# Transformer layer: latent attention, shared expert and top-6 routed experts

A Trainium2 kernel in raw Bass, and a series of changes to it. Each change is traced through the code, then its result is given.

`token_pipeline` takes 8192 tokens as 64 tiles of 128, and `experts_and_norm` then runs 64 experts. Every engine has its own program over the same iterations: in iteration i the stages work on tiles i + 2 to i - 6, with unrolled iterations at both ends and an `eng.Fori` loop between them. PSUM holds six single banks (`b2` to `b7`) and `score_ps`, whose two banks `s0` and `s1` are used in turn for scores, probability transposes, `xf` transposes and ranks. Only semaphores order the engines: `Count.at(t, k)` gives the value reached after k increments for tile t, it is 0 for an integer tile below 0, and it is capped at the total for integer tiles. Reuse of a bank or an SBUF buffer is held back by waits on its last reader.

## The inputs

The reference program's inputs, by name, type and shape:

~~~text
L0_attn_h_t: float32 [4, 2048, 512]
L0_attn_Wc: float32 [512, 128]
L0_attn_bc: float32 [128]
L0_attn_Wcq: float32 [128, 512]
L0_attn_bcq: float32 [512]
L0_attn_Wqr: float32 [128, 256]
L0_attn_bqr: float32 [256]
L0_attn_Wckv: float32 [512, 128]
L0_attn_bckv: float32 [128]
L0_attn_Wck: float32 [128, 512]
L0_attn_bck: float32 [512]
L0_attn_Wkr: float32 [512, 256]
L0_attn_bkr: float32 [256]
L0_attn_Wv: float32 [128, 512]
L0_attn_bv: float32 [512]
L0_attn_Wo: float32 [512, 512]
L0_attn_bo: float32 [512]
L0_ffn_gate_w: float32 [64, 512]
L0_ffn_gate_up_proj: float32 [64, 512, 384]
L0_ffn_down_proj: float32 [64, 192, 512]
L0_ffn_shared_gate_w: float32 [384, 512]
L0_ffn_shared_up_w: float32 [384, 512]
L0_ffn_shared_down_w: float32 [512, 384]
~~~

## The kernel

This version passes the check below. Parts that the changes do not touch are left out, as marked.

~~~python
from contextlib import ExitStack
import numpy as np
import concourse.bass as bass
from concourse import mybir
F32 = mybir.dt.float32
F32R = mybir.dt.float32r
BF16 = mybir.dt.bfloat16
I32 = mybir.dt.int32
U32 = mybir.dt.uint32
ALU = mybir.AluOpType
ACT = mybir.ActivationFunctionType
AX = mybir.AxisListType
P = 128
T = 4 * 2048
NT = T // P
D = 512
KD = D // P
H = 16
DH = 32
DR = 16
DQ = DH + DR
HS = 64
DC = 128
SCALE = 1.0 / float(np.sqrt(DQ))
E = 64
TOPK = 6
CAP = 128
I = 192
SI = 384
EPS = 1e-5
B4 = 4
NBLK = P // (2 * B4)
BIG = 1.0e30
PI = I // 2
NW = 4
G = 2
GU = SI + E // 2
C_ID, C_TRI, C_NEG, C_IOTA, C_ROW, C_TILE, C_MISS, C_END = np.cumsum([0, P, P, B4, P, 1, 1, 1]).tolist()
# ... lines 39 to 50 left out
    def __init__(self, sem, per, total, n=1, place=0):
        self.sem, self.per, self.total, self.n, self.place = sem, per, total, n, place
    def at(self, t, k=None):
        k = self.per if k is None else k
        if not isinstance(t, int):
            return t * (self.per // self.n) + (k - self.place * self.per // self.n)
        m = (t - self.place) // self.n
        return min(max(m * self.per + k, 0) if m >= 0 else 0, self.total // self.n * self.per)
def settle(eng):
    eng.nop(nofuse=True)
def layer_kernel(nc, x, cst, w_lat, b_lat, w_q, b_q, w_ck, b_ck, w_v, b_v, w_o, b_o,
                 w_gu, w_sd, w_eg, w_ed, out):
    x1_d = nc.dram_tensor("x1_scratch", (T, D), F32).ap()
    xf_d = nc.dram_tensor("xf_scratch", (T + CAP, D + E), F32).ap()
    acc_d = [nc.dram_tensor(f"acc_scratch{n}", (T + CAP, D), F32).ap() for n in range(2)]
    h_d = nc.dram_tensor("h_scratch", (T, SI), F32).ap()
    v_d = nc.dram_tensor("v_scratch", (2, P, D), F32).ap()
    o_d = nc.dram_tensor("o_scratch", (2, P, D), F32).ap()
    rank_d = nc.dram_tensor("rank_scratch", (NT, E, P), BF16).ap()
    with ExitStack() as ctx:
        def sb(name, shape, dt=F32):
            return ctx.enter_context(nc.sbuf_tensor(name, shape, dt))
        with ExitStack() as early:
            wlat, wq, wck, wv = (early.enter_context(nc.sbuf_tensor(name, shape, F32R)) for name, shape in (
# ... lines 75 to 77 left out
        w_in = [Count(ctx.enter_context(nc.semaphore(f"w_in{n}")), 32, E, NW, n) for n in range(NW)]
# ... lines 79 to 88 left out
        ranks_in = ctx.enter_context(nc.semaphore("ranks_in"))
# ... lines 90 to 92 left out
def group(ap):
    return ap.rearrange("(g p r) d -> (g p) (r d)", p=P, r=G)
def token_pipeline(nc, x, cst, w_lat, b_lat, w_q, b_q, w_ck, b_ck, w_v, b_v, w_o, b_o, w_gu,
                   x1_d, xf_d, h_d, acc_d, v_d, o_d, rank_d, wlat, wq, wck, wv, load_expert, c, tri, all_ranks, ranks_in):
    ctx = ExitStack()
    with ctx:
        def sb(name, shape, dt=F32):
            return ctx.enter_context(nc.sbuf_tensor(name, shape, dt))
        def sem(name):
            return ctx.enter_context(nc.semaphore(name))
        def count(name, per=1, n=1, place=0):
            return Count(sem(name), per, NT, n, place)
        bank = [ctx.enter_context(nc.psum_tensor(f"bank{n}", [P, 512], F32)) for n in range(2, 8)]
        score_ps = ctx.enter_context(nc.psum_tensor("score_ps", [P, 1024], F32))
        b2, b3, b4, b5, b6, b7 = (b[:] for b in bank)
        s0, s1 = score_ps[:, 0:512], score_ps[:, 512:1024]
        rank_ps = s1[0:E, 0:P]
        ident = c[:, C_ID:C_ID + P]
        mhalf = sb("mhalf", [P, 1])
        wo = sb("wo", [P, 2, KD, D], F32R)
        wgu = sb("wgu", [P, 2, KD, 2 * GU], F32R)
        blat = sb("blat", [P, 512])
        bq = sb("bq", [P, H * DQ])
        bck = sb("bck", [P, D])
# ... lines 117 to 120 left out
        xT = sb("xT", [P, 2, KD, P], F32R)
        lat = sb("lat", [P, 2 * DC])
        latT = sb("latT", [P, 2, 2, 2, P], F32R)
        q = sb("q", [P, H, HS])
        k = sb("k", [P, 2, H, HS])
        v = sb("v", [P, D])
        vbd = sb("vbd", [P, 2, NBLK, 2, DH])
        qT_all = sb("qT", [P, P, H])
        kT_all = sb("kT", [P, P, H])
        qT, kT = qT_all[0:DQ], kT_all[0:DQ]
        prob = sb("prob", [P, NBLK, B4, H])
        probT = sb("probT", [P, 8, P])
        o = sb("o", [P, D])
        oin = sb("oin", [P, D])
        oT = sb("oT", [P, 2, KD, P], F32R)
        y = sb("y", [P, D])
# ... lines 137 to 159 left out
        ex = sb("ex", [P, E])
        esum = sb("esum", [P, 1])
        erec = sb("erec", [P, 1])
        chosen = sb("chosen", [P, E], BF16)
        rank = sb("rank", [E, 2, P], BF16)
        qs, ks = qT_all[:].rearrange("p t h -> p (t h)"), kT_all[:].rearrange("p t h -> p (t h)")
        vs = vbd[:].rearrange("p a n b d -> p (a n b d)")
        ps, pts = prob[:].rearrange("p n t h -> p (n t h)"), probT[:].rearrange("p n t -> p (n t)")
        parts = [(qs[:, 512 * n:512 * n + 512], wlat, n, w_lat[n * P:(n + 1) * P, :]) for n in range(KD)]
        parts += [(ks[:, 0:H * DQ], wq, 0, w_q), (ks[:, 768:1280], wck, 0, w_ck), (ks[:, 1280:1792], wv, 0, w_v)]
        parts += [(vs[:, D * n:D * n + D], wo, n, w_o[n * P:(n + 1) * P, :]) for n in range(KD)]
        parts += [(stage, wgu, n, w_gu[n * P:(n + 1) * P, :])
                  for n, stage in enumerate((ps[:, 0:2 * GU], pts[:, 0:2 * GU], qs[:, 0:2 * GU], qs[:, 1024:1024 + 2 * GU]))]
        SPLIT_BEFORE = {13: 4, 14: 4}
        PART_AT = [-1] * 4 + [0] * 9 + [1] * 2
# ... lines 175 to 196 left out
        pe_latT = count("pe_latT")
        pe_q = count("pe_q", 2)
        pe_k = count("pe_k")
        pe_v = count("pe_v")
        pe_qT = count("pe_qT", 2)
        pe_kT = count("pe_kT", 2)
        pe_s = count("pe_s", 2)
        pe_pT = count("pe_pT", 2)
        pe_pv = count("pe_pv")
        pe_oT = count("pe_oT")
        pe_wo = count("pe_wo")
        pe_xfT = count("pe_xfT")
        pe_gu = count("pe_gu", 2)
        pe_rank = count("pe_rank")
        a_xT = count("a_xT")
        a_latT = count("a_latT")
        a_qT = count("a_qT", 4)
        a_kT = count("a_kT", 4)
        a_exp = count("a_exp", 2)
        a_pT = count("a_pT", 2)
        a_oT = count("a_oT")
        a_xfT = count("a_xfT")
        a_th = count("a_th", 2)
        a_gate = count("a_gate")
# ... lines 221 to 226 left out
        d_y = count("d_y")
        d_lat = count("d_lat", 2)
        d_q = count("d_q", 2)
        d_k = count("d_k")
        d_v = count("d_v")
        d_s = count("d_s", 9)
        d_pv = count("d_pv")
        d_h = count("d_h", 4)
        d_r = count("d_r", 9)
        g_rstd = [count(f"g_rstd{n}", 2) for n in range(3)]
        g_x1 = count("g_x1")
        block = ctx.enter_context(nc.Block())
        FIRST, LOOP, LAST = -2, 8, NT + 6
        REST = NT - 2
        PAIRS = (REST - LOOP) // 2
        assert LOOP + 2 * PAIRS == REST
        def active(t):
            return not isinstance(t, int) or 0 <= t < NT
        def pipeline(eng, iteration):
            for i in range(FIRST, LOOP):
                iteration(i, i % 2)
            with eng.Fori(0, PAIRS) as r:
                for u in range(2):
                    iteration(r * 2 + (LOOP + u), (LOOP + u) % 2)
            for i in range(REST, LAST):
                iteration(i, i % 2)
        def rows(ap, t):
            return ap[t * P:(t + 1) * P, :] if isinstance(t, int) else ap[bass.ts(t, P), :]
        @block.sync
        def _(sp):
# ... lines 257 to 259 left out
            for n, (stage, _, _, src) in enumerate(parts):
                if n in SPLIT_BEFORE:
                    sp.wait_ge(part_lo, SPLIT_BEFORE[n])
                sp.dma_start(stage, src).then_inc(part_in[n], 16)
                if n == KD - 1:
                    sp.dma_start(blat[:], b_lat.partition_broadcast(P)).then_inc(latent_bias_in, 16)
            def load_ranks(a, b):
                sp.dma_start(all_ranks[a:b].rearrange("n e t -> n (e t)"),
                             rank_d[a:b].rearrange("n e t -> n (e t)")).then_inc(ranks_in, 16)
            def iteration(i, par):
                if active(i - 3):
                    sp.wait_ge(d_pv.sem, d_pv.at(i - 3))
                    sp.wait_ge(o_in.sem, o_in.at(i - 5))
                    dst = o_d[1 - par].rearrange("(c g b t) (h d) -> g b (t h) c d", c=8, g=2, b=2, h=H)
                    src = o[:].rearrange("p (c b d) -> p b c d", c=8, b=2)
                    for g in range(2):
                        for b in range(2):
                            sp.dma_start(dst[g, b], src[64 * g:64 * g + 64, b]).then_inc(o_out.sem, 16)
                    sp.wait_ge(o_out.sem, o_out.at(i - 3))
                    sp.wait_ge(pe_oT.sem, pe_oT.at(i - 4))
# ... lines 280 to 284 left out
                if isinstance(i, int) and i == FIRST:
                    sp.wait_ge(zeroed, 2)
                    sp.dma_start(xf_d[T:T + CAP, :], zero[:]).then_inc(scratch_init, 16)
                    for a in acc_d:
# ... lines 289 to 300 left out
                if active(i - 6):
                    sp.wait_ge(a_rank.sem, a_rank.at(i - 6))
                    settle(sp)
                    dst = rank_d[i - 6] if isinstance(i, int) else rank_d[bass.ds(i - 6, 1)].rearrange("o e t -> (o e) t")
                    sp.dma_start(dst, rank[:, par, :]).then_inc(rank_out[par].sem, 16)
                if isinstance(i, int) and i == 1:
                    sp.wait_ge(zeroed, 3)
                if active(i - 1):
                    sp.wait_ge(d_v.sem, d_v.at(i - 1))
                    sp.wait_ge(v_in[1 - par].sem, v_in[1 - par].at(i - 3))
                    sp.dma_start(v_d[1 - par], v[:]).then_inc(v_out.sem, 16)
                    sp.wait_ge(v_out.sem, v_out.at(i - 1))
                    settle(sp)
                    sp.wait_ge(pe_pv.sem, pe_pv.at(i - 3))
                    settle(sp)
                    src = v_d[1 - par].rearrange("(cg b t) (j d) -> b (t j) cg d", cg=NBLK, b=2, j=H)
                    for b in range(2):
                        sp.dma_start(vbd[64 * b:64 * b + 64, 1 - par, :, b, :], src[b]).then_inc(v_in[1 - par].sem, 16)
                if active(i - 5):
                    sp.wait_ge(d_r.sem, d_r.at(i - 5))
                    settle(sp)
                    sp.dma_start(rows(xf_d, i - 5), xf[:, 1 - par, :]).then_inc(xf_out[1 - par].sem, 16)
                    sp.wait_ge(d_h.sem, d_h.at(i - 5))
                    settle(sp)
# ... lines 325 to 343 left out
        def _(pe):
            pe.wait_ge(consts_in, 16)
            pe.wait_ge(cast_done, 1)
            def transposes(dst, srcs, done):
                for n, s in enumerate(srcs):
                    last = nc.tensor.transpose(dst[0:s.shape[1], n * P:(n + 1) * P], s, ident)
                last.then_inc(done.sem, 1)
            def product(dst, lhs, rhs, low, t, done):
                for n, (a, b) in enumerate(zip(lhs, rhs)):
                    nc.tensor.matmul(dst, a[:, 0], b[:, 0], start=(n == 0), stop=False)
                    nc.tensor.matmul(dst, a[:, 0], b[:, 1], start=False, stop=False)
                pe.wait_ge(low.sem, low.at(t))
                for n, (a, b) in enumerate(zip(lhs, rhs)):
                    last = nc.tensor.matmul(dst, a[:, 1], b[:, 0], start=False, stop=(n == len(lhs) - 1))
                last.then_inc(done.sem, 1)
            def turn(src, done, n, dst):
                transposes(dst, [src[:, 2 * m:2 * m + 2, :].rearrange("p h d -> p (h d)")
                                 for m in range(4 * n, 4 * n + 4)], done)
            def scores(blocks):
                for blk in blocks:
                    for g in range(2):
                        t0 = (blk // 2) * 16 + g * 8 + (blk % 2) * B4
                        last = nc.tensor.matmul(score_ps[64 * g:64 * g + 64, blk * 64:blk * 64 + 64],
                                                qT[:, t0:t0 + B4, :].rearrange("p t h -> p (t h)"),
                                                kT[:, t0:t0 + B4, :].rearrange("p t h -> p (t h)"),
                                                start=True, stop=True)
                return last
            def iteration(i, par):
                if active(i - 2):
                    pe.wait_ge(d_q.sem, d_q.at(i - 2))
                    pe.wait_ge(d_latT.sem, d_latT.at(i - 1))
# ... lines 375 to 378 left out
                if isinstance(i, int) and i == 0:
                    pe.wait_ge(part_lo, KD)
                if isinstance(i, int) and i == 1:
                    pe.wait_ge(part_lo, KD + 3)
                if isinstance(i, int) and i == 2:
                    pe.wait_ge(part_lo, len(parts))
                if active(i):
                    pe.wait_ge(a_xT.sem, a_xT.at(i))
                    pe.wait_ge(d_q.sem, d_q.at(i - 2))
                    product(b5, [xT[:, :, n, :] for n in range(KD)], [wlat[:, :, n, :] for n in range(KD)], d_xT, i, pe_lat)
                if active(i - 5):
                    pe.wait_ge(d_ln[2].sem, d_ln[2].at(i - 5))
                    pe.wait_ge(a_pT.sem, a_pT.at(i - 3, 1))
                    transposes(s0, [xf[:, 1 - par, n * P:(n + 1) * P] for n in range(KD)], pe_xfT)
                if active(i - 2):
                    pe.wait_ge(d_k.sem, d_k.at(i - 2))
                    pe.wait_ge(d_lat.sem, d_lat.at(i - 2))
                    pe.wait_ge(a_qT.sem, a_qT.at(i - 2, 2))
                    turn(k[:, par], pe_kT, 0, b3)
                    pe.wait_ge(d_xT.sem, d_xT.at(i))
                    turn(k[:, par], pe_kT, 1, b2)
                if active(i - 1):
                    pe.wait_ge(a_latT.sem, a_latT.at(i - 1))
                    pe.wait_ge(d_k.sem, d_k.at(i - 2))
                    product(b6, [latT[:, 1 - par, :, 1, :]], [wv[:, :, 0, :]], d_latT, i - 1, pe_v)
                if active(i - 5):
                    pe.wait_ge(a_xfT.sem, a_xfT.at(i - 5))
                    pe.wait_ge(a_qT.sem, a_qT.at(i - 2))
                    pe.wait_ge(d_y.sem, d_y.at(i - 4))
                    product(b7[:, 0:GU], [xfT[:, :, n, :] for n in range(KD)], [wgu[:, :, n, 0:GU] for n in range(KD)],
                            d_xfT, i - 5, pe_gu)
                if active(i - 5):
                    pe.wait_ge(d_pv.sem, d_pv.at(i - 3))
                    product(b4[:, 0:GU], [xfT[:, :, n, :] for n in range(KD)], [wgu[:, :, n, GU:] for n in range(KD)],
                            d_xfT, i - 5, pe_gu)
                if active(i - 2):
                    pe.wait_ge(a_kT.sem, a_kT.at(i - 2))
                    pe.wait_ge(d_xfT.sem, d_xfT.at(i - 5))
                    pe.wait_ge(a_pT.sem, a_pT.at(i - 3))
                    settle(pe)
                    scores(range(0, NBLK // 2)).then_inc(pe_s.sem, 1)
                if active(i - 3):
                    pe.wait_ge(o_in.sem, o_in.at(i - 3))
                    pe.wait_ge(a_kT.sem, a_kT.at(i - 2, 2))
                    transposes(b3, [oin[:, n * P:(n + 1) * P] for n in range(KD)], pe_oT)
                if active(i - 2):
                    pe.wait_ge(a_rank.sem, a_rank.at(i - 6))
                    settle(pe)
                    scores(range(NBLK // 2, NBLK)).then_inc(pe_s.sem, 1)
                if active(i - 1):
                    pe.wait_ge(d_h.sem, d_h.at(i - 5))
                    pe.wait_ge(d_r.sem, d_r.at(i - 5, 2))
                    for n, b in enumerate((b4, b5)):
                        if n == 1:
                            pe.wait_ge(d_lat.sem, d_lat.at(i))
# ... lines 434 to 449 left out
                    transposes(s1, [pr[:, n * P:(n + 1) * P] for n in range(4, 8)], pe_pT)
                if active(i - 1):
                    pe.wait_ge(d_v.sem, d_v.at(i - 1))
                    product(b6, [latT[:, 1 - par, :, 1, :]], [wck[:, :, 0, :]], d_latT, i - 1, pe_k)
                if active(i + 1):
                    pe.wait_ge(d_ln[0].sem, d_ln[0].at(i + 1))
                    pe.wait_ge(a_kT.sem, a_kT.at(i - 2, 4))
                    transposes(b2, [xn[:, n * P:(n + 1) * P] for n in range(KD)], pe_xT)
                if active(i - 5):
                    pe.wait_ge(d_r.sem, d_r.at(i - 5, 7))
                    pe.wait_ge(a_pT.sem, a_pT.at(i - 2))
                    nc.tensor.matmul(rank_ps, chosen[:], tri[:], start=True, stop=True).then_inc(pe_rank.sem, 1)
                if active(i - 2):
                    pe.wait_ge(a_pT.sem, a_pT.at(i - 2))
                    pe.wait_ge(d_q.sem, d_q.at(i - 1, 1))
                    pe.wait_ge(v_in[par].sem, v_in[par].at(i - 2))
                    settle(pe)
                    for n in range(8):
                        for g in range(2):
                            last = nc.tensor.matmul(b4[64 * g:64 * g + 64, n * 64:n * 64 + 64],
                                                    probT[:, n, 64 * g:64 * g + 64],
                                                    vbd[:, par, 2 * n + g].rearrange("p b d -> p (b d)"),
                                                    start=True, stop=True)
                    last.then_inc(pe_pv.sem, 1)
            pipeline(pe, iteration)
        @block.scalar
        def _(act):
            def split(i):
                for n, (stage, w, m, _) in enumerate(parts):
                    if PART_AT[n] == i:
                        act.wait_ge(part_in[n], 16)
                        nc.scalar.copy(w[:, 0, m, :], stage).then_inc(part_hi, 1)
            def copy(dst, src, done):
                nc.scalar.copy(dst, src).then_inc(done.sem, 1)
            def iteration(i, par):
                def spread(dst, src, done, n):
                    dv = dst.rearrange("p t (m a) -> p a m t", a=2)
                    for a in range(2):
                        copy(dv[:, a, 4 * n:4 * n + 4, :],
                             src[64 * a:64 * a + DQ, :].rearrange("p (m t) -> p m t", t=P), done)
                if isinstance(i, int) and i == 0:
                    for dst, src in ((bq, b_q), (bck, b_ck), (bv, b_v), (bo, b_o)):
                        act.dma_start(dst[:], src.partition_broadcast(P)).then_inc(biases_in, 16)
                if isinstance(i, int) and i in PART_AT:
                    split(i)
                if isinstance(i, int) and i == 2:
                    act.wait_ge(part_lo, len(parts))
                if active(i - 2):
                    act.wait_ge(pe_s.sem, pe_s.at(i - 3))
                    act.wait_ge(pe_qT.sem, pe_qT.at(i - 2, 1))
                    spread(qT, b3, a_qT, 0)
                    act.wait_ge(pe_qT.sem, pe_qT.at(i - 2, 2))
                    spread(qT, b7, a_qT, 1)
                if active(i - 5):
                    act.wait_ge(pe_xfT.sem, pe_xfT.at(i - 5))
                    act.wait_ge(pe_gu.sem, pe_gu.at(i - 6))
                    copy(xfT[:, 0].rearrange("p k t -> p (k t)"), s0, a_xfT)
                if active(i - 2):
                    act.wait_ge(pe_kT.sem, pe_kT.at(i - 2, 1))
                    spread(kT, b3, a_kT, 0)
                    act.wait_ge(pe_kT.sem, pe_kT.at(i - 2, 2))
                    spread(kT, b2, a_kT, 1)
                if active(i - 5):
                    for n, b in enumerate((b7, b4)):
                        act.wait_ge(pe_gu.sem, pe_gu.at(i - 5, n + 1))
                        act.wait_ge(d_h.sem, d_h.at(i - 6))
                        nc.scalar.activation(th[:, n, :], b[:, 0:I], ACT.Tanh, scale=0.5).then_inc(a_th.sem, 1)
                if active(i - 3):
# ... lines 518 to 548 left out
        def _(dve):
            nc.vector.memset(zero[:], 0.0).then_inc(zeroed, 1)
            nc.vector.memset(q[:], 0.0)
            nc.vector.memset(k[:], 0.0)
# ... lines 553 to 555 left out
            nc.vector.memset(rep[:, 6:7], -1.0e38)
            nc.vector.memset(rep[:, 7:8], -2.0e38).then_inc(zeroed, 1)
            dve.wait_ge(consts_in, 16)
            nc.vector.tensor_copy(tri[:], c[:, C_TRI:C_TRI + P]).then_inc(cast_done, 1)
            dve.wait_ge(zeroed, 2)
            dve.wait_ge(cast_done, 1)
            def split(i):
                for n, (stage, w, m, _) in enumerate(parts):
                    if PART_AT[n] == i:
                        dve.wait_ge(part_hi, n + 1)
                        nc.vector.tensor_tensor(w[:, 1, m, :], stage, w[:, 0, m, :].bitcast(F32),
                                                ALU.subtract).then_inc(part_lo, 1)
            def stats(n, src, t):
                nc.vector.bn_stats(st[n][:], src).then_inc(d_ln[n].sem, 1)
                dve.wait_ge(d_ln[n].sem, d_ln[n].at(t, 1))
                dve.wait_ge(g_rstd[n].sem, g_rstd[n].at(t - 1))
                settle(dve)
                nc.vector.bn_aggr(mv[n][:], st[n][:]).then_inc(d_ln[n].sem, 1)
            def normalise(n, dst, src, t):
                dve.wait_ge(g_rstd[n].sem, g_rstd[n].at(t))
                nc.vector.tensor_scalar(dst, src, mv[n][:, 0:1], rstd[n][:, 0:1], ALU.subtract,
                                        ALU.mult).then_inc(d_ln[n].sem, 1)
            def low_part(dst, src, done):
                nc.vector.tensor_tensor(dst[:, 1].rearrange("p k t -> p (k t)"), src,
                                        dst[:, 0].bitcast(F32).rearrange("p k t -> p (k t)"),
                                        ALU.subtract).then_inc(done.sem, 1)
            def gated(i, n, b):
                dve.wait_ge(a_th.sem, a_th.at(i - 5, n + 1))
                dve.wait_ge(h_out.sem, h_out.at(i - 6))
                nc.vector.scalar_tensor_tensor(th[:, n, :], th[:, n, :], 1.0, b[:, 0:I], ALU.add,
                                               ALU.mult).then_inc(d_h.sem, 1)
                if n == 0:
                    dve.wait_ge(a_gate.sem, a_gate.at(i - 6))
# ... lines 589 to 591 left out
                nc.vector.scalar_tensor_tensor(h[:, n * I:(n + 1) * I], th[:, n, :], 0.5, b[:, I:2 * I], ALU.mult,
                                               ALU.mult).then_inc(d_h.sem, 1)
            def iteration(i, par):
                if active(i + 1):
# ... lines 596 to 631 left out
                if active(i - 5):
# ... lines 633 to 635 left out
                    dve.wait_ge(d_r.sem, d_r.at(i - 5, 3))
                    nc.vector.tensor_scalar(ntop[:], top[:, 0:1], -1.0, None, ALU.mult).then_inc(d_r.sem, 1)
                    nc.vector.tensor_copy(rep[:, 0:TOPK], top[:, 0:TOPK]).then_inc(d_r.sem, 1)
                    dve.wait_ge(d_r.sem, d_r.at(i - 5, 5))
                    settle(dve)
                    nc.vector.match_replace(lgr[:], rep[:], lg[:], -3.0e38).then_inc(d_r.sem, 1)
                sp4 = score_ps[:].rearrange("p (n t h) -> p n t h", n=NBLK, t=B4)
                half = [slice(n * NBLK // 2, (n + 1) * NBLK // 2) for n in range(2)]
                if active(i - 2):
                    dve.wait_ge(pe_s.sem, pe_s.at(i - 2, 1))
                    nc.vector.tensor_reduce(smax4[:, half[0]], sp4[:, half[0]], AX.X, ALU.max).then_inc(d_s.sem, 1)
                if active(i - 3):
                    dve.wait_ge(a_oT.sem, a_oT.at(i - 3))
                    low_part(oT, b3, d_oT)
                if active(i - 2):
                    dve.wait_ge(pe_s.sem, pe_s.at(i - 2, 2))
                    nc.vector.tensor_reduce(smax4[:, half[1]], sp4[:, half[1]], AX.X, ALU.max).then_inc(d_s.sem, 1)
                    dve.wait_ge(d_s.sem, d_s.at(i - 2, 2))
                    neg = c[:, C_NEG:C_NEG + B4].unsqueeze(1).broadcast_to([P, NBLK, B4])
                    nc.vector.tensor_tensor(smask4[:], smax4[:], neg, ALU.add).then_inc(d_s.sem, 1)
                    dve.wait_ge(d_s.sem, d_s.at(i - 2, 3))
                    nc.vector.tensor_reduce(smax[:], smask4[:], AX.X, ALU.max).then_inc(d_s.sem, 1)
# ... lines 658 to 674 left out
                if active(i - 3):
                    dve.wait_ge(pe_wo.sem, pe_wo.at(i - 3))
                    dve.wait_ge(d_ln[1].sem, d_ln[1].at(i - 4))
                    nc.vector.tensor_tensor(y[:], b7, bo[:], ALU.add).then_inc(d_y.sem, 1)
                if active(i - 5):
                    dve.wait_ge(d_r.sem, d_r.at(i - 5, 6))
# ... lines 681 to 688 left out
                if active(i - 1):
                    dve.wait_ge(pe_k.sem, pe_k.at(i - 1))
                    nc.vector.tensor_tensor(k[:, 1 - par, :, 0:DH], b6[:].rearrange("p (h d) -> p h d", d=DH),
                                            bck[:].rearrange("p (h d) -> p h d", d=DH), ALU.add).then_inc(d_k.sem, 1)
                if active(i - 3):
                    dve.wait_ge(g_x1.sem, g_x1.at(i - 4))
# ... lines 695 to 698 left out
                if active(i - 5):
                    dve.wait_ge(a_gate.sem, a_gate.at(i - 5))
                    nc.vector.reciprocal(erec[:], esum[:]).then_inc(d_r.sem, 1)
                    dve.wait_ge(d_r.sem, d_r.at(i - 5, 8))
                    nc.vector.tensor_scalar(xf[:, 1 - par, D:D + E], ex[:], erec[:, 0:1], None, ALU.mult).then_inc(d_r.sem, 1)
                if active(i - 2):
                    dve.wait_ge(a_exp.sem, a_exp.at(i - 2))
                    nc.vector.tensor_reduce(ssum[:], prob[:].rearrange("p n t h -> p n (t h)"), AX.X,
                                            ALU.add).then_inc(d_s.sem, 1)
                    dve.wait_ge(d_s.sem, d_s.at(i - 2, 8))
                    dve.wait_ge(d_pv.sem, d_pv.at(i - 3))
                    nc.vector.reciprocal(srec[:], ssum[:]).then_inc(d_s.sem, 1)
                if active(i - 2):
                    dve.wait_ge(pe_pv.sem, pe_pv.at(i - 2))
                    dve.wait_ge(o_out.sem, o_out.at(i - 3))
                    dve.wait_ge(d_s.sem, d_s.at(i - 2))
                    nc.vector.tensor_tensor(o[:].rearrange("p (n d) -> p n d", d=DH),
                                            b4[:].rearrange("p (n d) -> p n d", d=DH),
                                            srec[:].unsqueeze(2).broadcast_to([P, NBLK, DH]), ALU.mult).then_inc(d_pv.sem, 1)
            pipeline(dve, iteration)
        @block.gpsimd
        def _(pool):
            pool.wait_ge(zeroed, 2)
            def root(n, t):
                pool.wait_ge(d_ln[n].sem, d_ln[n].at(t, 2))
                settle(pool)
                nc.gpsimd.tensor_scalar(ve[n][:], mv[n][:, 1:2], EPS, None, ALU.add).then_inc(g_rstd[n].sem, 1)
                pool.wait_ge(g_rstd[n].sem, g_rstd[n].at(t, 1))
                nc.gpsimd.tensor_tensor(rstd[n][:], ve[n][:], mhalf[:], ALU.pow).then_inc(g_rstd[n].sem, 1)
            def iteration(i, par):
                if active(i + 1):
                    root(0, i + 1)
                if active(i - 4):
                    root(2, i - 4)
                if isinstance(i, int) and i == 0:
                    pool.wait_ge(part_lo, 11)
                    nc.gpsimd.memset(vbd[:], 0.0).then_inc(zeroed, 1)
                if active(i - 3):
                    root(1, i - 3)
                    pool.wait_ge(d_ln[1].sem, d_ln[1].at(i - 3))
                    pool.wait_ge(xres_in.sem, xres_in.at(i - 3))
                    pool.wait_ge(x1_out.sem, x1_out.at(i - 4))
                    pool.wait_ge(d_ln[2].sem, d_ln[2].at(i - 4))
                    nc.gpsimd.tensor_tensor(x1[:], yn[:], xres[:], ALU.add).then_inc(g_x1.sem, 1)
            pipeline(pool, iteration)
def experts_and_norm(nc, w1, w2, w_in, load_expert, xf_d, h_d, acc_d, x1_d, w_sd, out, c, tri, rank, ranks_in):
    with ExitStack() as ctx:
        def sb(name, shape, dt=F32):
            return ctx.enter_context(nc.sbuf_tensor(name, shape, dt))
        def count(name, per=1, n=1, place=0):
            return Count(ctx.enter_context(nc.semaphore(name)), per, E, n, place)
        rowsT_ps, hidT_ps, out_ps, ends_ps = (ctx.enter_context(nc.psum_tensor(f"e_ps{n}", [P, 512], F32))[:]
                                             for n in range(4))
        gu_bank = [ctx.enter_context(nc.psum_tensor(f"e_gu{n}", [P, 512], F32))[:] for n in range(2)]
        gu_ps = [b[:, 0:2 * I] for b in gu_bank]
        find_ps = [ctx.enter_context(nc.psum_tensor(f"e_find{n}", [P, 256], F32))[:] for n in range(2)]
# ... lines 755 to 782 left out
        NR = 8
# ... lines 784 to 790 left out
        setup = ctx.enter_context(nc.semaphore("setup"))
# ... lines 792 to 808 left out
        def tiles(name, per=1):
            return Count(ctx.enter_context(nc.semaphore(name)), per, NT)
        def groups(name, per=1, n=1, place=0):
            return Count(ctx.enter_context(nc.semaphore(name)), per, NG, n, place)
        NG = NT // G
        wsd_in = ctx.enter_context(nc.semaphore("wsd_in"))
        wsd_hi = ctx.enter_context(nc.semaphore("wsd_hi"))
        wsd_lo = ctx.enter_context(nc.semaphore("wsd_lo"))
        ready = ctx.enter_context(nc.semaphore("f_ready"))
# ... lines 818 to 830 left out
        FIRST, LOOP, LAST = -5, 6, E + 1
        ROUNDS = (E - 5 - LOOP) // NW
        REST = LOOP + ROUNDS * NW
        assert REST + 5 <= E
        def active(e):
            return not isinstance(e, int) or 0 <= e < E
        def pipeline(eng, iteration):
            for j in range(FIRST, LOOP):
                iteration(j, j % NW)
            with eng.Fori(0, ROUNDS) as r:
                for u in range(NW):
                    iteration(r * NW + (LOOP + u), (LOOP + u) % NW)
            for j in range(REST, LAST):
                iteration(j, j % NW)
# ... lines 845 to 852 left out
        def rows(ap, t):
            return ap[t * P:(t + 1) * P, :] if isinstance(t, int) else ap[bass.ts(t, P), :]
        @block.sync
        def _(sp):
            with sp.Fori(1, E // NW) as r:
                for u in range(NW):
                    sp.wait_ge(e_out.sem, e_out.at((r - 1) * NW + u))
                    settle(sp)
                    load_expert(sp, r * NW + u, u)
            def load_hidden(g, u):
                sp.dma_start(hid_rows[:, u], rows(group(h_d), g)).then_inc(h_in[u].sem, 16)
            def load_residual(g, u):
                sp.dma_start(res[:, u], rows(group(x1_d), g)).then_inc(res_in[u].sem, 16)
            def load_routed(g, u):
                for dst, a in zip((acc[:, u], acc2[u]), acc_d):
                    sp.dma_start(dst, rows(group(a[0:T, :]), g)).then_inc(acc_in[u].sem, 16)
            sp.dma_start(wsd_raw[:], w_sd.rearrange("(c p) n -> p c n", p=P)).then_inc(wsd_in, 16)
            for u in range(NR):
                load_hidden(u, u)
                load_residual(u, u)
            for n in range(2):
                sp.wait_ge(added[n].sem, added[n].at(E - 2 + n))
            for u in range(NR):
                load_routed(u, u)
            def refill(g, u):
                if not isinstance(g, int) or g + NR < NG:
                    sp.wait_ge(p_hT.sem, p_hT.at(g * 2 + 1))
                    settle(sp)
                    load_hidden(g + NR, u)
                    sp.wait_ge(g_sum.sem, g_sum.at(g))
                    settle(sp)
                    load_routed(g + NR, u)
                    sp.wait_ge(out_done[u].sem, out_done[u].at(g))
                    settle(sp)
                    load_residual(g + NR, u)
            ring(sp, refill)
        @block.tensor
        def _(pe):
            pe.wait_ge(ranks_in, 32)
            nc.tensor.matmul(ends_ps[0:NT, 0:E], tri[0:NT, 0:NT], rank[:, :, P - 1], start=True, stop=True).then_inc(setup, 1)
            def of(ap, e):
                return ap[:, e, :] if isinstance(e, int) else ap[:, bass.ds(e, 1), :].rearrange("n o t -> n (o t)")
            def iteration(j, place):
                par = place % 2
                if active(j):
                    pe.wait_ge(ea_xT.sem, ea_xT.at(j))
                    pe.wait_ge(w_in[place].sem, w_in[place].at(j))
                    pe.wait_ge(ed_h.sem, ed_h.at(j - 2))
                    for n in range(KD):
                        last = nc.tensor.matmul(gu_ps[par], xgT[:, par, n, :], w1[:, place, n, :],
                                                start=(n == 0), stop=(n == KD - 1))
                    last.then_inc(e_gu.sem, 1)
                if active(j - 1):
                    pe.wait_ge(ed_h.sem, ed_h.at(j - 1))
                    pe.wait_ge(ea_hT.sem, ea_hT.at(j - 2))
                    for n in range(2):
                        last = nc.tensor.transpose(hidT_ps[0:PI, n * P:(n + 1) * P],
                                                   hid[:, 1 - par, :].rearrange("p (i c) -> p c i", c=2)[:, n, :],
                                                   ident)
                    last.then_inc(e_hT.sem, 1)
                if active(j + 1):
                    pe.wait_ge(x_got[(place + 1) % NW].sem, x_got[(place + 1) % NW].at(j + 1))
                    pe.wait_ge(ea_xT.sem, ea_xT.at(j))
                    for n in range(KD):
                        last = nc.tensor.transpose(rowsT_ps[:, n * P:(n + 1) * P],
                                                   xg[:, (place + 1) % NW, 0:D].rearrange("p (i c) -> p c i", c=KD)[:, n, :],
                                                   ident)
                    last.then_inc(e_xT.sem, 1)
                if active(j - 1):
                    pe.wait_ge(ea_hT.sem, ea_hT.at(j - 1))
                    pe.wait_ge(ea_out.sem, ea_out.at(j - 2))
                    for n in range(2):
                        last = nc.tensor.matmul(out_ps, hidT[:, n, :], w2[0:PI, (place - 1) % NW, n, :],
                                                start=(n == 0), stop=(n == 1))
                    last.then_inc(e_out.sem, 1)
                if active(j + 4):
                    pe.wait_ge(ed_sel.sem, ed_sel.at(j + 4))
                    pe.wait_ge(ed_idx.sem, ed_idx.at(j + 2))
                    nc.tensor.matmul(find_ps[par][:, 0:P], sel[:], of(rank, j + 4), start=True, stop=True)
                    nc.tensor.matmul(find_ps[par][:, P:P + 3], sel[:], of(base, j + 4), start=True,
                                     stop=True).then_inc(e_find.sem, 1)
            pipeline(pe, iteration)
            def turn(g, u, n):
                pe.wait_ge(h_in[u].sem, h_in[u].at(g))
                pe.wait_ge(v_hT.sem, v_hT.at(g * 2 + (n - 2)))
                for m in range(SI // P):
                    last = nc.tensor.transpose(hT_ps[n][:, m * P:(m + 1) * P],
                                               hid_rows[:, u, n * SI + m * P:n * SI + (m + 1) * P], ident)
                last.then_inc(p_hT.sem, 1)
# ... lines 942 to 965 left out
            def iteration(j, place):
                par = place % 2
                if active(j - 1):
                    act.wait_ge(e_hT.sem, e_hT.at(j - 1))
                    act.wait_ge(e_out.sem, e_out.at(j - 2))
                    nc.scalar.copy(hidT[:].rearrange("p c s -> p (c s)"), hidT_ps[0:PI, 0:2 * P]).then_inc(ea_hT.sem, 1)
                if active(j + 1):
                    act.wait_ge(e_xT.sem, e_xT.at(j + 1))
                    act.wait_ge(e_gu.sem, e_gu.at(j - 1))
                    nc.scalar.copy(xgT[:, 1 - par].rearrange("p k s -> p (k s)"), rowsT_ps).then_inc(ea_xT.sem, 1)
                if active(j - 1):
                    act.wait_ge(e_out.sem, e_out.at(j - 1))
                    act.wait_ge(added[1 - par].sem, added[1 - par].at(j - 1 - NW))
                    nc.scalar.copy(eo[:, (place - 1) % NW, :], out_ps).then_inc(ea_out.sem, 1)
                if active(j):
                    act.wait_ge(e_gu.sem, e_gu.at(j))
                    act.wait_ge(ed_h.sem, ed_h.at(j - 2))
                    nc.scalar.activation(tanh[:, par, :], gu_ps[par][:, 0:I], ACT.Tanh, scale=0.5).then_inc(ea_tanh.sem, 1)
                if isinstance(j, int) and j == E - 1:
                    act.wait_ge(wsd_in, 16)
                    nc.scalar.copy(wsd[:, 0], wsd_raw[:]).then_inc(wsd_hi, 1)
            pipeline(act, iteration)
            def high_part(g, n):
                act.wait_ge(p_hT.sem, p_hT.at(g * 2 + n))
                act.wait_ge(p_sh.sem, p_sh.at(g * 2 + (n - 2)))
                nc.scalar.copy(hT[:, n, 0].rearrange("p k t -> p (k t)"), hT_ps[n][:, 0:SI]).then_inc(s_hT.sem, 1)
# ... lines 992 to 998 left out
            def store(g, u):
                act.wait_ge(g_sum.sem, g_sum.at(g))
                settle(act)
                act.dma_start(rows(group(out), g), res[:, u]).then_inc(out_done[u].sem, 16)
# ... lines 1003 to 1028 left out
            def column(ap, e):
                return ap[:, e:e + 1] if isinstance(e, int) else ap[:, bass.ds(e, 1)]
# ... lines 1031 to 1081 left out
            def low_part(g, n):
                dve.wait_ge(s_hT.sem, s_hT.at(g * 2 + n))
                nc.vector.tensor_tensor(hT[:, n, 1].rearrange("p k t -> p (k t)"), hT_ps[n][:, 0:SI],
                                        hT[:, n, 0].bitcast(F32).rearrange("p k t -> p (k t)"),
                                        ALU.subtract).then_inc(v_hT.sem, 1)
# ... lines 1087 to 1110 left out
            def iteration(j, place):
                par = place % 2
                if active(j + 3):
                    pool.wait_ge(ed_gidx.sem, ed_gidx.at(j + 3))
                    pool.wait_ge(e_xT.sem, e_xT.at(j - 1))
                    pool.wait_ge(ed_gate.sem, ed_gate.at(j - 1))
                    settle(pool)
                    nc.gpsimd.indirect_dma_start(xg[:, (place + 3) % NW, :], None, xf_d, bass.IndirectOffsetOnAxis(
                        gidx[:, (place + 3) % NW, :].bitcast(U32), 0)).then_inc(x_got[(place + 3) % NW].sem, 16)
                if active(j - 1):
                    pool.wait_ge(ea_out.sem, ea_out.at(j - 1))
                    pool.wait_ge(ed_sidx.sem, ed_sidx.at(j - 1))
                    pool.wait_ge(added[1 - par].sem, added[1 - par].at(j - 3))
                    settle(pool)
                    nc.gpsimd.indirect_dma_start(acc_d[1 - par], bass.IndirectOffsetOnAxis(
                        sidx[:, (place - 1) % NW, :].bitcast(U32), 0), eo[:, (place - 1) % NW, :], None,
                        compute_op=ALU.add).then_inc(added[1 - par].sem, 16)
# ... lines 1128 to 1151 left out
            def body(g, u):
                if not isinstance(g, int) or g > 0:
                    residual(g - 1, (u - 1) % NR)
                invert(g, u)
            ring(pool, body)
            residual(NG - 1, NR - 1)
def kernel(**inputs):
# ... lines 1159 to 1177 left out
    args = [nc.dram_tensor(n, v.shape, mybir.dt.from_np(v.dtype), kind="ExternalInput").ap() for n, v in arrays.items()]
    out = nc.dram_tensor("out", (T, D), F32, kind="ExternalOutput").ap()
# ... lines 1180 to 1183 left out
~~~

## The check

Each version is built for the chip and then run in the instruction-level simulator with its race detector on. The run must end, and the outputs must be finite and agree with the reference within bounds. A version can fail by a data race (a PSUM bank conflict among them), a semaphore race, a deadlock, NaN or inf, wrong values, a read of memory that it has not written, or a refusal by the build. The simulator fills memory that was never written with NaN and refuses most reads of bytes that still belong to an earlier tile.

## Change 1, to the kernel above

~~~diff
--- before.py
+++ after.py
@@ -388,7 +388,7 @@
                     product(b5, [xT[:, :, n, :] for n in range(KD)], [wlat[:, :, n, :] for n in range(KD)], d_xT, i, pe_lat)
                 if active(i - 5):
                     pe.wait_ge(d_ln[2].sem, d_ln[2].at(i - 5))
-                    pe.wait_ge(a_pT.sem, a_pT.at(i - 3, 1))
+                    pe.wait_ge(d_pv.sem, d_pv.at(i - 3))
                     transposes(s0, [xf[:, 1 - par, n * P:(n + 1) * P] for n in range(KD)], pe_xfT)
                 if active(i - 2):
                     pe.wait_ge(d_k.sem, d_k.at(i - 2))
~~~

Before the tensor engine transposes `xf` into `s0`, it now waits for `d_pv` of tile i - 3 instead of the first `a_pT` count of that tile. Two things are to be checked: whether `d_pv.at(i - 3)` implies that the Scalar engine's read of `s0` for that tile is over, and whether the Vector engine can reach that count without any later tensor-engine instruction.

In iteration i - 1 the tensor engine passes `pe.wait_ge(a_pT.sem, a_pT.at(i - 2))`, which there names tile i - 3 and both of its counts, 2(i - 2), before the probability-times-value matmuls. The last of these raises `pe_pv`. The Vector engine's iteration i - 1 waits for that count before the multiplication that raises `d_pv` to i - 2, which is `d_pv.at(i - 3)`. Both `a_pT` counts of tile i - 3, and so also the old value 2(i - 3) + 1, lie ahead of it. The Scalar engine's read of `s0` is over.

The multiplication ends Vector iteration i - 1. There its printed waits on tensor-engine counts name `pe_s` and `pe_pv` of tile i - 3 and `pe_k` of tile i - 2, all raised in tensor iteration i - 1, and `pe_wo` of tile i - 4, which no line between the new wait and the `b4` product raises. Tensor iteration i already stops at `d_pv.at(i - 3)`, under the same `active(i - 5)`, before its `b4` product. The wait moves up past the `xf` transposes, both `turn` calls and the products into `b6` and `b7`. The printed waits on their `pe_xfT`, `pe_kT` and `pe_gu` counts stand in Scalar iteration i; the `b6` product that raises `pe_v` needs `d_k.at(i - 2)` from Vector iteration i - 1, behind which no printed line of that iteration waits for `pe_v`. No circle closes.

Verdict: it passes the check.

Result: the version passed the check.

## Change 2, to the kernel above

~~~diff
--- before.py
+++ after.py
@@ -393,7 +393,7 @@
                 if active(i - 2):
                     pe.wait_ge(d_k.sem, d_k.at(i - 2))
                     pe.wait_ge(d_lat.sem, d_lat.at(i - 2))
-                    pe.wait_ge(a_qT.sem, a_qT.at(i - 2, 2))
+                    pe.wait_ge(a_qT.sem, a_qT.at(i - 2, 4))
                     turn(k[:, par], pe_kT, 0, b3)
                     pe.wait_ge(d_xT.sem, d_xT.at(i))
                     turn(k[:, par], pe_kT, 1, b2)
~~~

Before the first `turn` of `k` into `b3`, the tensor engine now waits for four `a_qT` counts of tile i - 2 instead of two. Two things are to be checked: whether the second `pe_qT` count, which the copies from `b7` need, is raised ahead of this wait, and whether the Scalar engine reaches its fourth `a_qT` increment without needing `pe_kT` of that tile.

After the changed wait the tensor engine's printed path to the first `scores` call holds the two `turn` calls on `k` and the products into `b6`, `b7` and `b4`; none of these raises `pe_qT`. That call is preceded by `a_kT.at(i - 2)`, and the Scalar engine makes the `kT` copies behind all four `qT` copies of the same iteration, the last two of which wait for `pe_qT.at(i - 2, 2)`. The passing kernel gets through this path, so the second `pe_qT` count must be raised ahead of the place where the wait stands.

Each `spread` makes two copies: `spread(qT, b3, a_qT, 0)` gives counts 1 and 2, and `spread(qT, b7, a_qT, 1)` gives 3 and 4. The old value 4(i - 2) + 2 already needed the Scalar engine inside iteration i with the `b3` copies finished. From there to 4(i - 2) + 4 its only wait is `pe_qT.at(i - 2, 2)`; the wait on `pe_kT.at(i - 2, 1)` stands after the `xfT` copy. The fourth increment comes without `pe_kT`, and the larger value still includes both reads of `b3`.

Verdict: it passes the check.

Result: the version passed the check.

## Change 3, to the kernel above

~~~diff
--- before.py
+++ after.py
@@ -107,6 +107,7 @@
         b2, b3, b4, b5, b6, b7 = (b[:] for b in bank)
         s0, s1 = score_ps[:, 0:512], score_ps[:, 512:1024]
         rank_ps = s1[0:E, 0:P]
+        pv_ps = (b4[:, 0:256], s1[:, 256:512])
         ident = c[:, C_ID:C_ID + P]
         mhalf = sb("mhalf", [P, 1])
         wo = sb("wo", [P, 2, KD, D], F32R)
@@ -124,7 +125,8 @@
         q = sb("q", [P, H, HS])
         k = sb("k", [P, 2, H, HS])
         v = sb("v", [P, D])
-        vbd = sb("vbd", [P, 2, NBLK, 2, DH])
+        v_all = sb("vbd", [P, 4 * D])
+        vbd = v_all[:, 0:2 * D].rearrange("p (a n d) -> p a n d", a=2, d=DH)
         qT_all = sb("qT", [P, P, H])
         kT_all = sb("kT", [P, P, H])
         qT, kT = qT_all[0:DQ], kT_all[0:DQ]
@@ -163,7 +165,7 @@
         chosen = sb("chosen", [P, E], BF16)
         rank = sb("rank", [E, 2, P], BF16)
         qs, ks = qT_all[:].rearrange("p t h -> p (t h)"), kT_all[:].rearrange("p t h -> p (t h)")
-        vs = vbd[:].rearrange("p a n b d -> p (a n b d)")
+        vs = v_all[:]
         ps, pts = prob[:].rearrange("p n t h -> p (n t h)"), probT[:].rearrange("p n t -> p (n t)")
         parts = [(qs[:, 512 * n:512 * n + 512], wlat, n, w_lat[n * P:(n + 1) * P, :]) for n in range(KD)]
         parts += [(ks[:, 0:H * DQ], wq, 0, w_q), (ks[:, 768:1280], wck, 0, w_ck), (ks[:, 1280:1792], wv, 0, w_v)]
@@ -230,7 +232,7 @@
         d_k = count("d_k")
         d_v = count("d_v")
         d_s = count("d_s", 9)
-        d_pv = count("d_pv")
+        d_pv = count("d_pv", 2)
         d_h = count("d_h", 4)
         d_r = count("d_r", 9)
         g_rstd = [count(f"g_rstd{n}", 2) for n in range(3)]
@@ -304,7 +306,7 @@
                     dst = rank_d[i - 6] if isinstance(i, int) else rank_d[bass.ds(i - 6, 1)].rearrange("o e t -> (o e) t")
                     sp.dma_start(dst, rank[:, par, :]).then_inc(rank_out[par].sem, 16)
                 if isinstance(i, int) and i == 1:
-                    sp.wait_ge(zeroed, 3)
+                    sp.wait_ge(part_lo, KD + 3 + KD)
                 if active(i - 1):
                     sp.wait_ge(d_v.sem, d_v.at(i - 1))
                     sp.wait_ge(v_in[1 - par].sem, v_in[1 - par].at(i - 3))
@@ -315,7 +317,7 @@
                     settle(sp)
                     src = v_d[1 - par].rearrange("(cg b t) (j d) -> b (t j) cg d", cg=NBLK, b=2, j=H)
                     for b in range(2):
-                        sp.dma_start(vbd[64 * b:64 * b + 64, 1 - par, :, b, :], src[b]).then_inc(v_in[1 - par].sem, 16)
+                        sp.dma_start(vbd[64 * b:64 * b + 64, 1 - par], src[b]).then_inc(v_in[1 - par].sem, 16)
                 if active(i - 5):
                     sp.wait_ge(d_r.sem, d_r.at(i - 5))
                     settle(sp)
@@ -465,11 +467,13 @@
                     pe.wait_ge(v_in[par].sem, v_in[par].at(i - 2))
                     settle(pe)
                     for n in range(8):
-                        for g in range(2):
-                            last = nc.tensor.matmul(b4[64 * g:64 * g + 64, n * 64:n * 64 + 64],
-                                                    probT[:, n, 64 * g:64 * g + 64],
-                                                    vbd[:, par, 2 * n + g].rearrange("p b d -> p (b d)"),
-                                                    start=True, stop=True)
+                        for b in range(2):
+                            for g in range(2):
+                                h = (b + g) % 2
+                                last = nc.tensor.matmul(pv_ps[h][64 * g:64 * g + 64, n * DH:n * DH + DH],
+                                                        probT[64 * h:64 * h + 64, n, 64 * g:64 * g + 64],
+                                                        vbd[64 * h:64 * h + 64, par, 2 * n + g],
+                                                        start=True, stop=True)
                     last.then_inc(pe_pv.sem, 1)
             pipeline(pe, iteration)
         @block.scalar
@@ -712,9 +716,11 @@
                     dve.wait_ge(pe_pv.sem, pe_pv.at(i - 2))
                     dve.wait_ge(o_out.sem, o_out.at(i - 3))
                     dve.wait_ge(d_s.sem, d_s.at(i - 2))
-                    nc.vector.tensor_tensor(o[:].rearrange("p (n d) -> p n d", d=DH),
-                                            b4[:].rearrange("p (n d) -> p n d", d=DH),
-                                            srec[:].unsqueeze(2).broadcast_to([P, NBLK, DH]), ALU.mult).then_inc(d_pv.sem, 1)
+                    for b in range(2):
+                        nc.vector.tensor_tensor(o[:].rearrange("p (n b d) -> p b n d", b=2, d=DH)[:, b],
+                                                pv_ps[b].rearrange("p (n d) -> p n d", d=DH),
+                                                srec[:].rearrange("p (n b) -> p b n", b=2)[:, b].unsqueeze(2).broadcast_to(
+                                                    [P, NBLK // 2, DH]), ALU.mult).then_inc(d_pv.sem, 1)
             pipeline(dve, iteration)
         @block.gpsimd
         def _(pool):
@@ -730,9 +736,6 @@
                     root(0, i + 1)
                 if active(i - 4):
                     root(2, i - 4)
-                if isinstance(i, int) and i == 0:
-                    pool.wait_ge(part_lo, 11)
-                    nc.gpsimd.memset(vbd[:], 0.0).then_inc(zeroed, 1)
                 if active(i - 3):
                     root(1, i - 3)
                     pool.wait_ge(d_ln[1].sem, d_ln[1].at(i - 3))
~~~

The probability-times-value product becomes half-height matmuls into `b4` and `s1[:, 256:512]`, `vbd` drops its zero padding, and two Vector instructions fill `o`. Two things are to be checked: whether the second `scores` call is ordered after both `d_pv` increments of the previous tile, and whether the writes to `s1[:, 256:512]` are safe beside the Scalar engine's read of `rank_ps` in that bank.

`count("d_pv", 2)` matches the two Vector instructions, so `d_pv.at(i - 3)` is 2(i - 2). From iteration 5 on the tensor engine waits for it before `product(b4[:, 0:GU], ...)`, which stands ahead of the second `scores` call. Wherever a rank exists, those scores enter `s1` after both reads of the previous tile.

At the end of iteration i the tensor engine issues the rank matmul of tile i - 5 into `rank_ps`, which is `s1[0:E, 0:P]`: partitions 0 to 63 of the second `score_ps` bank. Its `pe_rank` increment releases the Scalar engine's read. The next tensor instructions wait for `a_pT.at(i - 2)`, `d_q.at(i - 1, 1)` and `v_in[par].at(i - 2)`, then start the product. With b = 1 and g = 0, h is 1, and the matmul writes partitions 0 to 63 of `s1[:, 256:512]`, the same bank.

No wait on `a_rank` for tile i - 5 stands between the two; that count is awaited one iteration later, before the second `scores`. The Trainium skill's page "PSUM — Partial Sum Buffer" says that two engines in one bank and quadrant collide even on disjoint columns. The Scalar read and the product writes are an unordered pair.

Verdict: it fails with a data race.

Result: the version failed with a data race.

~~~text
PsumBankConflict: PSUM bank conflict (core 0): Activation READ(score_ps) and the earlier PE WRITE(score_ps) both use PSUM bank 7, partitions 0-31, and nothing orders them: the earlier instruction is PE instruction #584 and engine Activation is only synchronized with PE instructions through #569. Two engines may not access one 2048-byte PSUM bank within the same 32-partition quadrant at the same time, reads included and whether or not their bytes overlap (here partitions 0-63 on PE and 0-63 on Activation): the bank is one single-ported RAM per partition and the hardware does not arbitrate. On trn2 the NEFF runs to completion and NRT reports TRAINIUM_NC_ERROR_TYPE_PSUM_COLLISION (NRT_EXEC_COMPLETED_WITH_ERR, code 1004), a colliding read can return corrupted data and a colliding Activation or DVE write is mostly dropped; measured for every pairing of a PE write, an Activation read or write and a DVE read or write in one block, clean across quadrants and across banks. Order the two with a semaphore wait, or put them on different banks. (neuron-cc's scheduler fences such pairs, in a pass concourse does not run; Tile serializes the accesses to each PSUM bank.)
[cut]
~~~

## Change 4, on top of change 1

~~~diff
--- before.py
+++ after.py
@@ -388,7 +388,7 @@
                     product(b5, [xT[:, :, n, :] for n in range(KD)], [wlat[:, :, n, :] for n in range(KD)], d_xT, i, pe_lat)
                 if active(i - 5):
                     pe.wait_ge(d_ln[2].sem, d_ln[2].at(i - 5))
-                    pe.wait_ge(d_pv.sem, d_pv.at(i - 3))
+                    pe.wait_ge(a_pT.sem, a_pT.at(i - 3, 1))
                     transposes(s0, [xf[:, 1 - par, n * P:(n + 1) * P] for n in range(KD)], pe_xfT)
                 if active(i - 2):
                     pe.wait_ge(d_k.sem, d_k.at(i - 2))
@@ -415,6 +415,7 @@
                     pe.wait_ge(a_kT.sem, a_kT.at(i - 2))
                     pe.wait_ge(d_xfT.sem, d_xfT.at(i - 5))
                     pe.wait_ge(a_pT.sem, a_pT.at(i - 3))
+                    pe.wait_ge(d_pv.sem, d_pv.at(i - 3))
                     settle(pe)
                     scores(range(0, NBLK // 2)).then_inc(pe_s.sem, 1)
                 if active(i - 3):
~~~

The transposes of `xf` into `s0` wait on the first `a_pT` count of tile i - 3 again, and the `d_pv` wait moves to the first `scores` call. Two things are to be checked: whether `a_pT.at(i - 3, 1)` covers the last earlier use of `s0`, and whether the Vector engine reaches `d_pv.at(i - 3)` without the scores held behind that wait.

In this version the probability-times-value product writes `b4`, not `s0`. The last reader of `s0` for tile i - 3 is the Scalar copy into `probT`, counted by `a_pT` with two per tile, so `a_pT.at(i - 3, 1)` is 2(i - 3) + 1. In iteration i - 1 the tensor engine has already passed `a_pT.at(i - 2)`, there tile i - 3 with value 2(i - 2), before its rank matmul and again before the product. The restored wait covers that last use of `s0`, and program order on the tensor engine covers it as well.

`d_pv` of tile i - 3 is raised by the last instruction of Vector iteration i - 1. It waits for `pe_pv` of tile i - 3, raised at the end of tensor iteration i - 1, for `o_out` of tile i - 4 and for the Vector engine's own `d_s`. The scores held back are those of tile i - 2, and the Vector engine first asks for them with `pe_s.at(i - 2, 1)` in iteration i, behind that increment. From iteration 5 on, the tensor engine has met the same value before its `b4` product, so the new wait binds only in iterations 3 and 4. No circle forms.

Verdict: it passes the check.

Result: the version passed the check.
